# A change to a kernel

A Trainium2 kernel in raw Bass. Each change is traced through the code before it is run; then its result is given, and at the end why.

## The inputs

From the reference program:

~~~python
kernel_name = 'mk_cond_seq_d1_seqx_r4_d685b3'
~~~

The reference program's inputs, by name, type and shape:

~~~text
x: float32 [8, 256, 288]
cond_1152: float32 [8, 288]
L0_cond_w_mod: float32 [288, 1728]
L0_cond_b_mod: float32 [1728]
L0_cond_w_qkv: float32 [288, 864]
L0_cond_b_qkv: float32 [864]
L0_cond_g_q: float32 [18]
L0_cond_g_k: float32 [18]
L0_cond_w_proj: float32 [288, 288]
L0_cond_b_proj: float32 [288]
L0_cond_w1: float32 [288, 1152]
L0_cond_b1: float32 [1152]
L0_cond_w2: float32 [1152, 288]
L0_cond_b2: float32 [288]
~~~

## The kernel

This version passes the check below. Parts that the changes do not touch are left out, as marked.

~~~python
from contextlib import ExitStack
import concourse.bass as bass
from concourse import mybir
F32 = mybir.dt.float32
F32R = mybir.dt.float32r
I32 = mybir.dt.int32
ACT = mybir.ActivationFunctionType
ALU = mybir.AluOpType
AX = mybir.AxisListType
P = 128
SEQS, SEQ, H = 8, 256, 288
NH = 16
HD = H // NH
MLP = 4 * H
TILES = SEQ // P
UNITS = NH // 2
GROUPS = NH // 4
FT = MLP // P
MU = (FT + 1) // 2
TAIL = H - 2 * P
TAIL3 = 3 * TAIL
STACK = TAIL3 + 2
ZW = 2 * P + TAIL3
OW = ZW + 2 * P
KM = H // 3
HALF = 64
SHIFT = 3 * HD
SROWS = SHIFT + 1
VW = 32
NMOD = 6 * H
EPS = 1e-6
SCORE_BOUND = 60.0
W_QKV, W_PROJ, W_1 = 0, 3 * H, 4 * H
W_ALL = 4 * H + MLP
QK = 2 * H
def dit_block(nc, x, condT, w_mod, b_mod, w_qkv, b_qkv, g_q, g_k, w_proj, b_proj, w1, b1, w2, b2,
# ... lines 37 to 39 left out
    with ExitStack() as ctx:
        def sb(name, shape, dt=F32):
            return ctx.enter_context(nc.sbuf_tensor(name, shape, dt))
        def sem(name):
            return ctx.enter_context(nc.semaphore(name))
# ... lines 45 to 54 left out
        def carve(start, *shape):
            size = shape[0] * shape[1]
            return arena[:, start:start + size].rearrange("p (u n) -> p u n", u=shape[0]), start + size
# ... lines 58 to 65 left out
        qk_norm, at = carve(at, 2, QK)
        q_gained, at = carve(at, 2, H)
        hidden, at = carve(at, 2, 2 * SEQ)
# ... lines 69 to 80 left out
        xs_hi = [sb(f"xs_hi_{n}", [P, 2, SEQ], F32R) for n in ("qkv", "mlp")]
        xs_lo = [sb(f"xs_lo_{n}", [P, 2, SEQ], F32R) for n in ("qkv", "mlp")]
        xs_tail = [sb(f"xs_tail_{n}", [STACK, SEQ], F32R) for n in ("qkv", "mlp")]
# ... lines 84 to 86 left out
        qk_stack = sb("qk_stack", [P, TILES, 2, NH, HALF], F32R)
        qT = sb("qT", [P, UNITS, SEQ], F32R)
        kT = sb("kT", [P, UNITS, SEQ], F32R)
        v_ext = sb("v_ext", [P, TILES, NH, VW])
        hid_hi = sb("hid_hi", [P, 2, 2 * SEQ], F32R)
        hid_lo = sb("hid_lo", [P, 2, 2 * SEQ], F32R)
        ident = sb("ident", [P, P])
        ident_r = sb("ident_r", [P, P], F32R)
# ... lines 95 to 99 left out
        mod_cur = [sb(f"mod_cur_{n}", [P, 2, 3]) for n in ("qkv", "mlp")]
# ... lines 101 to 104 left out
        bound = sb("bound", [P, 1])
        flag = sb("flag", [P, 1], I32)
        minus_half = sb("minus_half", [P, 2 * NH])
        ln_stats = sb("ln_stats", [P, TILES, 6])
        ln_mv = sb("ln_mv", [P, TILES, 2])
        ln_var = sb("ln_var", [P, TILES])
        ln_rstd = sb("ln_rstd", [P, TILES])
        qk_sum = sb("qk_sum", [P, 2 * NH])
        qk_var = sb("qk_var", [P, 2 * NH])
        qk_rstd = sb("qk_rstd", [P, 2 * NH])
        o_recip = sb("o_recip", [P, NH])
        neg_max = sb("neg_max", [P, TILES, NH])
        shiftT = sb("shiftT", [NH, SEQ])
        psum = ctx.enter_context(nc.psum_tensor("psum", [P, 8, 512], F32))
        hidden_bank = (2, 5)
# ... lines 120 to 130 left out
        both = ("qkv", "mlp")
# ... lines 132 to 136 left out
        s_modc = [sem(f"mod_copied_{n}") for n in both]
        s_zT = [sem(f"z_transposed_{n}") for n in both]
        s_xv = [sem(f"x_modulated_{n}") for n in both]
        s_round = [sem(f"x_rounded_{n}") for n in both]
        s_xs = [sem(f"x_split_{n}") for n in both]
        s_qkv = sem("qkv_done")
        s_sq, s_v = sem("squares_done"), sem("v_read")
        s_qsum, s_qvar, s_qrstd = sem("square_sums_done"), sem("qk_variance"), sem("qk_rstd_ready")
        s_qkn, s_qg = sem("qk_normalised"), sem("q_gained_ready")
        s_qround, s_stack = sem("qk_rounded"), sem("qk_stack_ready")
        s_st, s_stq, s_stk = sem("stack_tile_done"), sem("q_stack_transposed"), sem("k_stack_transposed")
        s_qT, s_kT = sem("qT_written"), sem("kT_written")
        s_score, s_exp = sem("scores_done"), sem("exp_done")
# ... lines 150 to 153 left out
        s_proj, s_pg, s_x2 = sem("proj_done"), sem("proj_gated"), sem("x2_ready")
        s_x2c = sem("x2_handed_on")
        s_up, s_gelu = sem("mlp_up_done"), sem("gelu_done")
        s_hround, s_hs, s_down = sem("hidden_rounded"), sem("hidden_split"), sem("mlp_down_done")
        s_yg, s_y, s_out = sem("mlp_gated"), sem("y_ready"), sem("y_stored")
        s_ms, s_mx = sem("shift_scores_done"), sem("shift_maxima_done")
        s_mT, s_mc, s_md = sem("maxima_transposed"), sem("maxima_copied"), sem("shift_rows_written")
        block = ctx.enter_context(nc.Block())
        def passes(engine, body):
            body(0, True, False)
            body(1, True, True)
            with engine.Fori(2, SEQS - 1) as p:
                body(p, True, True)
            body(SEQS - 1, False, True)
# ... lines 168 to 177 left out
        def _(sp):
            def row(v):
                return v.rearrange("(o n) -> o n", o=1)
            sp.dma_start(cond[:, :, :], condT.rearrange("(k p) b -> p k b", p=KM)).then_inc(s_cond, 16)
            for i, g in enumerate((g_q, g_k)):
                sp.dma_start(g_both[:, i, :], row(g).broadcast_to((P, HD))).then_inc(s_g, 16)
            sp.dma_start(x_ln[:, :, :], x_seqs[0]).then_inc(s_x, 16)
            sp.dma_start(raw_mod[0:KM, :, :], w_mod.rearrange("(k p) n -> p k n", p=KM)).then_inc(s_modraw, 16)
            sp.dma_start(raw_mod[KM:KM + 1, 2, :], row(b_mod)).then_inc(s_modraw, 16)
            for w, b, c, s in ((w_qkv, b_qkv, W_QKV, s_qkvraw), (w_proj, b_proj, W_PROJ, s_wraw), (w1, b1, W_1, s_wraw)):
                n = w.shape[1]
                sp.dma_start(raw_w[:, 0:2, c:c + n], w[0:2 * P, :].rearrange("(k p) n -> p k n", p=P)).then_inc(s, 16)
                for r in range(3):
                    sp.dma_start(raw_w[r * TAIL:(r + 1) * TAIL, 2, c:c + n], w[2 * P:H, :]).then_inc(s, 16)
                for r in range(2):
                    sp.dma_start(raw_w[TAIL3 + r:TAIL3 + r + 1, 2, c:c + n], row(b)).then_inc(s, 16)
            sp.dma_start(raw_w2, w2.rearrange("(k p) n -> p k n", p=P)).then_inc(s_w2raw, 16)
            for r in range(2):
                sp.dma_start(gate2[r:r + 1, :], row(b2)).then_inc(s_w2raw, 16)
            sp.wait_ge(s_gate, 1)
            sp.dma_start(gate_scratch, gate_rows[:, :, :].rearrange("b g f -> b (g f)")).then_inc(s_stored, 16)
            sp.wait_ge(s_stored, 16)
            sp.wait_ge(s_flag, 1)
            needs_shift = sp.value_load(flag[0:1, 0:1], min_val=0, max_val=1)
            sp.wait_ge(s_wrest, 3)
            def body(p, more, prev):
                with sp.If(needs_shift > 0):
                    sp.wait_ge(s_mc, p + 1)
                    for j in range(2):
                        at_row = HALF * j + SHIFT
                        sp.dma_start(qT[at_row:at_row + 1, :, :].bitcast(F32),
                                     shiftT[UNITS * j:UNITS * (j + 1), :]).then_inc(s_md, 16)
                if more:
                    sp.wait_ge(s_z[0], p + 1)
                    sp.dma_start(x_ln[:, :, :], x_seqs[p + 1]).then_inc(s_x, 16)
                sp.wait_ge(s_x2, p * TILES)
                sp.dma_start(x_res[:, :, :], x_seqs[p]).then_inc(s_xres, 16)
                sp.wait_ge(s_pg, p * TILES)
                sp.dma_start(gate1[:, 0, :], gate_scratch[bass.ds(p, 1), 0:H].broadcast_to((P, H))).then_inc(s_g1, 16)
                if prev:
                    mlp_io(p - 1)
            def mlp_io(m):
                sp.wait_ge(s_yg, m * TILES)
                sp.dma_start(gate2[:, :], gate_scratch[bass.ds(m, 1), H:2 * H].broadcast_to((P, H))).then_inc(s_g2, 16)
                sp.wait_ge(s_y, m * TILES + TILES)
                sp.dma_start(out_seqs[m], y[:, :, :]).then_inc(s_out, 16)
            passes(sp, body)
            mlp_io(SEQS - 1)
            sp.wait_ge(s_out, 16 * SEQS)
        @block.gpsimd
        def _(pool):
            nc.gpsimd.memset(ident[:, :], 0.0).then_inc(s_ident0, 1)
            nc.gpsimd.memset(minus_half[:, :], -0.5).then_inc(s_const, 1)
            pool.wait_ge(s_ident0, 1)
            nc.gpsimd.affine_select(out=ident[:, :], in_=ident[:, :], compare_op=ALU.not_equal, fill=1.0, base=0,
                                    pattern=[[-1, P]], channel_multiplier=1).then_inc(s_ident, 1)
            def power(s_in, s_result, dst, src, n):
                pool.wait_ge(s_in, n)
                nc.gpsimd.tensor_tensor(dst, src, minus_half[:, 0:src.shape[1]], ALU.pow).then_inc(s_result, 1)
            def ln_power(which, n):
                power(s_var[which], s_rstd[which], ln_rstd[:, :], ln_var[:, :], n + 1)
            def copy_mod(which, n):
                pool.wait_ge(s_mod, 1)
                pool.wait_ge(s_xv[which], 3 * n)
                nc.gpsimd.tensor_copy(mod_cur[which][:, :, :], mod_all[:, 2 * which:2 * which + 2, :, n]).then_inc(s_modc[which], 1)
            def qk_gain(q, t):
                n = q * TILES + t
                power(s_qvar, s_qrstd, qk_rstd[:, :], qk_var[:, :], n + 1)
                pool.wait_ge(s_qkn, n + 1)
                nc.gpsimd.tensor_tensor(
                    q_gained[:, t, :].rearrange("p (h d) -> p h d", d=HD),
                    qk_norm[:, t, 0:H].rearrange("p (h d) -> p h d", d=HD),
                    gain[:, :].rearrange("p (o d) -> p o d", o=1).broadcast_to((P, NH, HD)), ALU.mult).then_inc(s_qg, 1)
            pool.wait_ge(s_const, 2)
            ln_power(0, 0)
            copy_mod(0, 0)
            pool.wait_ge(s_gain, 1)
            qk_gain(0, 0)
            qk_gain(0, 1)
            done = 0
            def step(ins):
                nonlocal done
                done += 1
                ins.then_inc(s_pstep, 1)
# ... lines 262 to 287 left out
            def body(p, more, prev):
                if more:
                    ln_power(0, p + 1)
                    copy_mod(0, p + 1)
                    qk_gain(p + 1, 0)
                    qk_gain(p + 1, 1)
                ln_power(1, p)
                copy_mod(1, p)
            passes(pool, body)
        @block.tensor
        def _(pe):
            pe.wait_ge(s_silu, 1)
            pe.wait_ge(s_modraw, 32)
            def mod_product(dst, lhs, rhs):
                for k in range(3):
                    rows = KM + (k == 2)
                    last = nc.tensor.matmul(dst, lhs(k, rows), rhs(k, rows), start=(k == 0), stop=(k == 2))
                return last
# ... lines 306 to 318 left out
            def ln_transpose(which, n, j):
                pe.wait_ge(s_z[which], n + 1)
                rows = P if j < 2 else TAIL3
                for t in range(TILES):
                    last = nc.tensor.transpose(psum[0:rows, 6 + j % 2, t * P:(t + 1) * P],
                                               z[:, t, j * P:j * P + rows], ident[:, :])
                last.then_inc(s_zT[which], 1)
            def qkv(q, t):
                pe.wait_ge(s_xs[0], 3 * q + 3)
                tok = slice(t * P, (t + 1) * P)
                for c in range(3):
                    last = dense(pe, psum[:, 3 * t + c, 0:H], lambda k: xs_hi[0][:, k, tok],
                                 lambda k: xs_lo[0][:, k, tok], xs_tail[0][:, tok],
                                 slice(W_QKV + c * H, W_QKV + (c + 1) * H), False)
                last.then_inc(s_qkv, 1)
            def stack_transpose(q, t, first):
                pe.wait_ge(s_stack, q * TILES + t + 1)
                for i in range(2):
                    n = 2 * t + i
                    for c, s_done, s_read in ((0, s_stq, s_qT), (1, s_stk, s_kT)):
                        if not (first and n == 0):
                            pe.wait_ge(s_read, 4 * q + n)
                        for k in range(4):
                            u = 4 * i + k
                            last = nc.tensor.matmul(
                                psum[:, 6 + c, k * P:(k + 1) * P],
                                qk_stack[:, t, c, 2 * u:2 * u + 2, :].rearrange("p h r -> p (h r)"),
                                ident_r[:, :], start=True, stop=True)
                        last.then_inc(s_done, 1)
            def scores(p, u):
                if u >= 2:
                    pe.wait_ge(s_exp, UNITS * p + u - 1)
                two = 2 * (u % 2)
                for kt in range(TILES):
                    for j in range(2):
                        rows = slice(HALF * j, HALF * j + SROWS)
                        last = nc.tensor.matmul(psum[:, two + j, kt * SEQ:(kt + 1) * SEQ],
                                                kT[rows, u, kt * P:(kt + 1) * P], qT[rows, u, :],
                                                start=True, stop=True)
                last.then_inc(s_score, 1)
# ... lines 359 to 381 left out
            def project(p, t):
                pe.wait_ge(s_ostack, 4 * p + 4)
                dense(pe, psum[:, 6 + t, 0:H], lambda k: o_stack[:, t, k * P:(k + 1) * P],
                      lambda k: o_stack[:, t, (2 + k) * P:(3 + k) * P], o_tail[:, t * P:(t + 1) * P],
                      slice(W_PROJ, W_PROJ + H), False).then_inc(s_proj, 1)
            def unit_tiles(i):
                return range(2 * i, min(2 * i + 2, FT))
            def up(m, i):
                if i >= 2:
                    pe.wait_ge(s_gelu, MU * m + i - 1)
                for f in unit_tiles(i):
                    last = dense(pe, psum[:, hidden_bank[i % 2], (f % 2) * SEQ:(f % 2 + 1) * SEQ],
                                 lambda k: xs_hi[1][:, k, :], lambda k: xs_lo[1][:, k, :], xs_tail[1][:, :],
                                 slice(W_1 + f * P, W_1 + (f + 1) * P), True)
                last.then_inc(s_up, 1)
            def down(m, i):
                pe.wait_ge(s_hs, MU * m + i + 1)
                for t in range(TILES):
                    if i == 0:
                        nc.tensor.matmul(psum[:, t, 0:H], ones_r[:, :], b2_rows[:, :], start=True, stop=False)
                    for f in unit_tiles(i):
                        tok = slice((f % 2) * SEQ + t * P, (f % 2) * SEQ + (t + 1) * P)
                        for n, (a, w) in enumerate(((hid_hi, w2_hi), (hid_hi, w2_lo), (hid_lo, w2_hi))):
                            last = nc.tensor.matmul(psum[:, t, 0:H], a[:, i % 2, tok], w[:, f, :],
                                                    start=False, stop=(f == FT - 1 and n == 2))
                last.then_inc(s_down, 1)
            def mlp(m, after_qkv):
                pe.wait_ge(s_xs[1], 3 * m + 3)
                if after_qkv:
                    pe.wait_ge(s_v, (m + 2) * TILES + TILES)
                up(m, 0)
                up(m, 1)
                if after_qkv:
                    pe.wait_ge(s_qkn, (m + 2) * TILES + TILES)
                for i in range(MU):
                    down(m, i)
                    if i + 2 < MU:
                        up(m, i + 2)
            pe.wait_ge(s_mod, 1)
            pe.wait_ge(s_ident, 1)
            ln_transpose(0, 0, 0)
            ln_transpose(0, 0, 1)
            pe.wait_ge(s_xv[0], 1)
            ln_transpose(0, 0, 2)
            pe.wait_ge(s_wqkv, 1)
            pe.wait_ge(s_gate, 1)
            qkv(0, 0)
            qkv(0, 1)
            pe.wait_ge(s_xv[0], 3)
            pe.wait_ge(s_const, 2)
            stack_transpose(0, 0, True)
            stack_transpose(0, 1, True)
            pe.wait_ge(s_flag, 1)
            needs_shift = pe.value_load(flag[0:1, 0:1], min_val=0, max_val=1)
            def body(p, more, prev):
                pe.wait_ge(s_qT, 4 * p + 4)
                pe.wait_ge(s_kT, 4 * p + 4)
                pe.wait_ge(s_v, p * TILES + TILES)
# ... lines 440 to 494 left out
                project(p, 1)
                if prev:
                    mlp(p - 1, more)
                if more:
                    pe.wait_ge(s_pg, p * TILES + TILES)
                    stack_transpose(p + 1, 0, True)
                    stack_transpose(p + 1, 1, True)
                    pe.wait_ge(s_qT, 4 * p + 8)
                    pe.wait_ge(s_kT, 4 * p + 8)
                else:
                    pe.wait_ge(s_pg, p * TILES + TILES)
                ln_transpose(1, p, 0)
                ln_transpose(1, p, 1)
# ... lines 508 to 515 left out
        def _(act):
            act.wait_ge(s_cond, 16)
            nc.scalar.activation(cond_tanh[:, :, :], cond[:, :, :], ACT.Tanh, scale=0.5).then_inc(s_tanh, 1)
            def modulate(which, n, j):
                xv = (xv_qkv, xv_mlp)[which]
                rows = P if j < 2 else TAIL3
                act.wait_ge(s_zT[which], 3 * n + j + 1)
                act.wait_ge(s_modc[which], n + 1)
                act.wait_ge(s_xs[which], 3 * n)
                nc.scalar.activation(xv[0:rows, j, :], psum[0:rows, 6 + j % 2, 0:SEQ], ACT.Identity,
                                     bias=mod_cur[which][0:rows, 0, j:j + 1],
                                     scale=mod_cur[which][0:rows, 1, j:j + 1]).then_inc(s_xv[which], 1)
            def qkv_read(q, t):
                act.wait_ge(s_qkv, q * TILES + t + 1)
                act.wait_ge(s_qsum, q * TILES)
                nc.scalar.activation(squares[:, t, :].rearrange("p (c n) -> p c n", c=2),
                                     psum[:, 3 * t:3 * t + 2, 0:H], ACT.Square).then_inc(s_sq, 1)
                act.wait_ge(s_pv, q * GROUPS)
                nc.scalar.activation(v_ext[:, t, :, 0:HD], psum[:, 3 * t + 2, 0:H].rearrange("p (h d) -> p h d", d=HD),
                                     ACT.Copy).then_inc(s_v, 1)
            def q_read(q, t):
                for i in range(2):
                    act.wait_ge(s_stq, 4 * q + 2 * t + i + 1)
                    act.wait_ge(s_score, UNITS * q)
                    nc.scalar.activation(qT[:, 4 * i:4 * i + 4, t * P:(t + 1) * P],
                                         psum[:, 6, :].rearrange("p (u n) -> p u n", u=4), ACT.Copy).then_inc(s_qT, 1)
            def exp(p, u):
                act.wait_ge(s_score, UNITS * p + u + 1)
                act.wait_ge(s_pv, GROUPS * p + u // 2 - 1 if u >= 4 else GROUPS * p)
                nc.scalar.activation(prob[:, u % 4, :].rearrange("p (c n) -> p c n", c=2),
                                     psum[:, 2 * (u % 2):2 * (u % 2) + 2, :], ACT.Exp).then_inc(s_exp, 1)
            def o_read(p, t):
                act.wait_ge(s_oback, p * TILES + t + 1)
                act.wait_ge(s_proj, p * TILES)
                nc.scalar.activation(o_stack[:, t, :], psum[:, 6, :], ACT.Copy).then_inc(s_ostack, 1)
                nc.scalar.activation(o_tail[0:TAIL3, t * P:(t + 1) * P], psum[0:TAIL3, 7, 0:P], ACT.Copy).then_inc(s_ostack, 1)
            def gelu(m, i):
                n = SEQ * len(range(2 * i, min(2 * i + 2, FT)))
                act.wait_ge(s_up, MU * m + i + 1)
                act.wait_ge(s_hs, MU * m + i - 1 if i >= 2 else MU * m)
                nc.scalar.activation(hidden[:, i % 2, 0:n], psum[:, hidden_bank[i % 2], 0:n],
                                     ACT.Gelu_apprx_tanh).then_inc(s_gelu, 1)
            for j in range(3):
                modulate(0, 0, j)
            act.wait_ge(s_const, 2)
            qkv_read(0, 0)
            qkv_read(0, 1)
            q_read(0, 0)
            q_read(0, 1)
            act.wait_ge(s_wrest, 3)
            def body(p, more, prev):
                for u in range(UNITS):
                    exp(p, u)
                    if more and u == 5:
                        modulate(0, p + 1, 0)
                        modulate(0, p + 1, 1)
                if more:
                    modulate(0, p + 1, 2)
                    qkv_read(p + 1, 0)
                o_read(p, 0)
                if more:
                    qkv_read(p + 1, 1)
                o_read(p, 1)
                if prev:
                    for i in range(MU):
                        gelu(p - 1, i)
                if more:
                    q_read(p + 1, 0)
                    q_read(p + 1, 1)
                for j in range(3):
                    modulate(1, p, j)
            passes(act, body)
# ... lines 588 to 590 left out
        def _(dve):
            done = 0
            def step(ins):
                nonlocal done
                done += 1
                ins.then_inc(s_setup, 1)
            def layernorm(which, n, src):
                for t in range(TILES):
                    last = nc.vector.bn_stats(ln_stats[:, t, :], src[:, t, :])
                last.then_inc(s_stats[which], 1)
                dve.wait_ge(s_gain, 1)
                dve.wait_ge(s_stats[which], n + 1)
                for t in range(TILES):
                    last = nc.vector.bn_aggr(ln_mv[:, t, :], ln_stats[:, t, :])
                last.then_inc(s_aggr[which], 1)
                dve.wait_ge(s_aggr[which], n + 1)
                nc.vector.tensor_scalar_add(ln_var[:, :], ln_mv[:, :, 1], EPS).then_inc(s_var[which], 1)
            def normalise(which, n, src):
                dve.wait_ge(s_rstd[which], n + 1)
                for t in range(TILES):
                    args = (ln_mv[:, t, 0:1], ln_rstd[:, t:t + 1], ALU.subtract, ALU.mult)
                    nc.vector.tensor_scalar(z[:, t, 0:H], src[:, t, :], *args)
                    last = nc.vector.tensor_scalar(
                        z[:, t, H:ZW].rearrange("p (r n) -> p r n", r=2),
                        src[:, t, 2 * P:H].rearrange("p (o n) -> p o n", o=1).broadcast_to((P, 2, TAIL)), *args)
                last.then_inc(s_z[which], 1)
            def split_x(which, n, j):
                xv, hi, lo, tail = (xv_qkv, xv_mlp)[which], xs_hi[which], xs_lo[which], xs_tail[which]
                dve.wait_ge(s_xv[which], 3 * n + j + 1)
                if j < 2:
                    nc.vector.tensor_copy(hi[:, j, :], xv[:, j, :]).then_inc(s_round[which], 1)
                    dve.wait_ge(s_round[which], 3 * n + j + 1)
                    nc.vector.tensor_tensor(lo[:, j, :], xv[:, j, :], hi[:, j, :], ALU.subtract).then_inc(s_xs[which], 1)
                else:
                    nc.vector.tensor_copy(tail[0:TAIL3, :], xv[0:TAIL3, 2, :]).then_inc(s_round[which], 1)
                    dve.wait_ge(s_round[which], 3 * n + 3)
                    low = slice(TAIL, 2 * TAIL)
                    nc.vector.tensor_tensor(tail[low, :], xv[low, 2, :], tail[low, :], ALU.subtract).then_inc(s_xs[which], 1)
            def heads(ap):
                return ap.rearrange("p (h d) -> p h d", d=HD)
            def qk_chain(q, t):
                n = q * TILES + t
                dve.wait_ge(s_sq, n + 1)
                nc.vector.tensor_reduce(qk_sum[:, :], heads(squares[:, t, :]), AX.X, ALU.add).then_inc(s_qsum, 1)
                dve.wait_ge(s_qsum, n + 1)
                nc.vector.tensor_scalar(qk_var[:, :], qk_sum[:, :], 1.0 / HD, EPS, ALU.mult, ALU.add).then_inc(s_qvar, 1)
                dve.wait_ge(s_qrstd, n + 1)
                for c in (1, 0):
                    last = nc.vector.tensor_tensor(
                        heads(qk_norm[:, t, c * H:(c + 1) * H]), heads(psum[:, 3 * t + c, 0:H]),
                        qk_rstd[:, c * NH:(c + 1) * NH].rearrange("p (h o) -> p h o", o=1).broadcast_to((P, NH, HD)), ALU.mult)
                last.then_inc(s_qkn, 1)
                dve.wait_ge(s_qkn, n + 1)
                dve.wait_ge(s_stk, 4 * q)
                for c in (1, 0):
                    if c == 0:
                        dve.wait_ge(s_qg, n + 1)
                    src = heads(qk_norm[:, t, H:QK] if c else q_gained[:, t, :])
                    step_to, low_at = (HD, 2 * HD) if c else (2 * HD, HD)
                    for r in range(2):
                        last = nc.vector.tensor_copy(qk_stack[:, t, c, :, r * step_to:r * step_to + HD], src)
                    last.then_inc(s_qround, 1)
                    dve.wait_ge(s_qround, 2 * n + 2 - c)
                    last = nc.vector.tensor_tensor(qk_stack[:, t, c, :, low_at:low_at + HD], src,
                                                   qk_stack[:, t, c, :, 0:HD], ALU.subtract)
                last.then_inc(s_stack, 1)
            def k_read(q, t):
                for i in range(2):
                    dve.wait_ge(s_stk, 4 * q + 2 * t + i + 1)
                    dve.wait_ge(s_score, UNITS * q)
                    nc.vector.tensor_copy(kT[:, 4 * i:4 * i + 4, t * P:(t + 1) * P],
                                          psum[:, 7, :].rearrange("p (u n) -> p u n", u=4)).then_inc(s_kT, 1)
            def attn_read(p, g):
                dve.wait_ge(s_pv, GROUPS * p + g + 1)
                dve.wait_ge(s_oT, p * TILES)
                nc.vector.tensor_copy(attn[:, g, :], psum[:, 4 + g % 2, 0:SEQ]).then_inc(s_attn, 1)
            def o_normalise(p, t):
                n = p * TILES + t
                of_head = psum[:, 6 + t, :].rearrange("p (h d) -> p h d", d=VW)
                dve.wait_ge(s_oT, n + 1)
                nc.vector.reciprocal(o_recip[:, :], of_head[:, :, HD]).then_inc(s_recip, 1)
                dve.wait_ge(s_recip, n + 1)
                nc.vector.tensor_tensor(heads(o_norm[:, t, :]), of_head[:, :, 0:HD],
                                        o_recip[:, :].rearrange("p (h o) -> p h o", o=1).broadcast_to((P, NH, HD)),
                                        ALU.mult).then_inc(s_on, 1)
            def o_split_tile(p, t):
                n = p * TILES + t
                dve.wait_ge(s_on, n + 1)
                dve.wait_ge(s_oback, p * TILES)
                nc.vector.tensor_copy(o_split[:, t, 0:H], o_norm[:, t, :])
                nc.vector.tensor_copy(o_split[:, t, H + TAIL:ZW], o_norm[:, t, 2 * P:H]).then_inc(s_oround, 1)
                dve.wait_ge(s_oround, n + 1)
                nc.vector.tensor_tensor(o_split[:, t, ZW:OW], o_norm[:, t, 0:2 * P], o_split[:, t, 0:2 * P], ALU.subtract)
                nc.vector.tensor_tensor(o_split[:, t, H:H + TAIL], o_norm[:, t, 2 * P:H], o_split[:, t, 2 * P:H],
                                        ALU.subtract).then_inc(s_os, 1)
            def residual(p, t):
                n = p * TILES + t
                dve.wait_ge(s_proj, n + 1)
                dve.wait_ge(s_g1, 16 * (p + 1))
                dve.wait_ge(s_x2c, p)
                nc.vector.tensor_tensor(x2[:, t, :], psum[:, 6 + t, 0:H], gate1[:, 0, :], ALU.mult).then_inc(s_pg, 1)
                dve.wait_ge(s_pg, n + 1)
                dve.wait_ge(s_xres, 16 * (p + 1))
                nc.vector.tensor_tensor(x2[:, t, :], x2[:, t, :], x_res[:, t, :], ALU.add).then_inc(s_x2, 1)
            def split_hidden(m, i):
                n = SEQ * len(range(2 * i, min(2 * i + 2, FT)))
                dve.wait_ge(s_gelu, MU * m + i + 1)
                dve.wait_ge(s_down, MU * m + i - 1 if i >= 2 else MU * m)
                nc.vector.tensor_copy(hid_hi[:, i % 2, 0:n], hidden[:, i % 2, 0:n]).then_inc(s_hround, 1)
                dve.wait_ge(s_hround, MU * m + i + 1)
                nc.vector.tensor_tensor(hid_lo[:, i % 2, 0:n], hidden[:, i % 2, 0:n], hid_hi[:, i % 2, 0:n],
                                        ALU.subtract).then_inc(s_hs, 1)
            def output(m):
                dve.wait_ge(s_down, MU * m + MU)
                dve.wait_ge(s_g2, 16 * (m + 1))
                dve.wait_ge(s_x2c, m + 1)
                dve.wait_ge(s_out, 16 * m)
                for t in range(TILES):
                    nc.vector.tensor_tensor(y[:, t, :], psum[:, t, 0:H], gate2[:, :], ALU.mult).then_inc(s_yg, 1)
                    dve.wait_ge(s_yg, m * TILES + t + 1)
                    nc.vector.tensor_tensor(y[:, t, :], y[:, t, :], x2_prev[:, t, :], ALU.add).then_inc(s_y, 1)
# ... lines 712 to 771 left out
            dve.wait_ge(s_setup, done)
            nc.vector.tensor_copy(w_tail[TAIL3:TAIL3 + 1, 0:3 * H], raw_w[TAIL3:TAIL3 + 1, 2, 0:3 * H]).then_inc(s_wqkv, 1)
            for j in range(3):
                split_x(0, 0, j)
            for t in range(TILES):
                qk_chain(0, t)
            k_read(0, 0)
            k_read(0, 1)
            dve.wait_ge(s_wrest, 3)
            needs_shift = dve.value_load(flag[0:1, 0:1], min_val=0, max_val=1)
            def body(p, more, prev):
# ... lines 783 to 810 left out
                    o_normalise(p, t)
                    o_split_tile(p, t)
                if more:
                    qk_chain(p + 1, 0)
                if prev:
                    split_hidden(p - 1, 0)
                if more:
                    qk_chain(p + 1, 1)
                if prev:
                    split_hidden(p - 1, 1)
                residual(p, 0)
                if prev:
                    split_hidden(p - 1, 2)
                residual(p, 1)
                dve.wait_ge(s_x2, p * TILES + TILES)
                layernorm(1, p, x2)
                if prev:
                    split_hidden(p - 1, 3)
                if more:
                    dve.wait_ge(s_zT[0], 3 * (p + 2))
                else:
                    dve.wait_ge(s_zT[0], 3 * (p + 1))
                normalise(1, p, x2)
                if prev:
                    split_hidden(p - 1, 4)
                    output(p - 1)
                dve.wait_ge(s_x2, p * TILES + TILES)
                dve.wait_ge(s_y, p * TILES)
                nc.vector.tensor_copy(x2_prev, x2).then_inc(s_x2c, 1)
                if more:
                    k_read(p + 1, 0)
                    k_read(p + 1, 1)
                if prev:
                    dve.wait_ge(s_up, MU * p)
                for j in range(3):
                    split_x(1, p, j)
# ... lines 847 to 850 left out
def kernel(x, cond_1152, L0_cond_w_mod, L0_cond_b_mod, L0_cond_w_qkv, L0_cond_b_qkv, L0_cond_g_q, L0_cond_g_k,
# ... lines 852 to 861 left out
    for name, a in arrays.items():
        a = np.ascontiguousarray(a)
        feeds[f"in_{name}"] = a
        args.append(nc.dram_tensor(f"in_{name}", a.shape, mybir.dt.from_np(a.dtype), kind="ExternalInput").ap())
    args.append(nc.dram_tensor("gate_scratch", (SEQS, 2 * H), F32, kind="Internal").ap())
    args.append(nc.dram_tensor("out_0", x.shape, F32, kind="ExternalOutput").ap())
# ... lines 868 to 871 left out
~~~

## The check

Each version is built for the chip and then run in the instruction-level simulator with its race detector on. The run must end, and the outputs must be finite and agree with the reference within bounds. A version can fail by a data race, a semaphore race, a deadlock, NaN or inf, wrong values, a read of memory that it has not written, or a refusal by the build. The simulator fills memory that was never written with NaN and refuses most reads of bytes that still belong to an earlier tile. The race detector takes semaphore waits and drains, with what follows from them, as order. Queue order serves between TensorE's matmuls and transposes, except in the row-tile case below; on another engine it does not order a compute instruction's write after an earlier compute instruction's read, whatever the distance. It also counts as data races, when nothing orders them, two engines on one PSUM bank and 32-partition quadrant, reads included; two matmuls from different row tiles of one tiling mode into one bank and quadrant; and two Pool instructions in which different Q7 cores both read or both write the same 16 partitions, the cores being counted from each operand's start partition. A wait on an engine's compute instruction covers its earlier compute instructions. Most reads of SBUF or PSUM bytes last written under another tensor's name are refused, padding included.

## Change 1, to the kernel above

~~~diff
--- before.py
+++ after.py
@@ -30,6 +30,8 @@
 NMOD = 6 * H
 EPS = 1e-6
 SCORE_BOUND = 60.0
+RSQRT_MAGIC = float(0x5F3759DF)
+RSQRT_STEPS = 12
 W_QKV, W_PROJ, W_1 = 0, 3 * H, 4 * H
 W_ALL = 4 * H + MLP
 QK = 2 * H
@@ -105,13 +107,16 @@
         bound = sb("bound", [P, 1])
         flag = sb("flag", [P, 1], I32)
         minus_half = sb("minus_half", [P, 2 * NH])
+        three_halves = sb("three_halves", [P, 2 * NH])
         ln_stats = sb("ln_stats", [P, TILES, 6])
         ln_mv = sb("ln_mv", [P, TILES, 2])
         ln_var = sb("ln_var", [P, TILES])
         ln_rstd = sb("ln_rstd", [P, TILES])
         qk_sum = sb("qk_sum", [P, 2 * NH])
-        qk_var = sb("qk_var", [P, 2 * NH])
-        qk_rstd = sb("qk_rstd", [P, 2 * NH])
+        qk_var = sb("qk_var", [P, TILES, 2 * NH])
+        qk_half = sb("qk_half", [P, 2 * NH])
+        qk_square = sb("qk_square", [P, 2 * NH])
+        qk_rstd = sb("qk_rstd", [P, TILES, 2 * NH])
         o_recip = sb("o_recip", [P, NH])
         neg_max = sb("neg_max", [P, TILES, NH])
         shiftT = sb("shiftT", [NH, SEQ])
@@ -137,11 +142,11 @@
         s_modc = [sem(f"mod_copied_{n}") for n in both]
         s_zT = [sem(f"z_transposed_{n}") for n in both]
         s_xv = [sem(f"x_modulated_{n}") for n in both]
-        s_round = [sem(f"x_rounded_{n}") for n in both]
         s_xs = [sem(f"x_split_{n}") for n in both]
         s_qkv = sem("qkv_done")
         s_sq, s_v = sem("squares_done"), sem("v_read")
         s_qsum, s_qvar, s_qrstd = sem("square_sums_done"), sem("qk_variance"), sem("qk_rstd_ready")
+        s_newton = sem("newton_step")
         s_qkn, s_qg = sem("qk_normalised"), sem("q_gained_ready")
         s_qround, s_stack = sem("qk_rounded"), sem("qk_stack_ready")
         s_st, s_stq, s_stk = sem("stack_tile_done"), sem("q_stack_transposed"), sem("k_stack_transposed")
@@ -154,7 +159,7 @@
         s_proj, s_pg, s_x2 = sem("proj_done"), sem("proj_gated"), sem("x2_ready")
         s_x2c = sem("x2_handed_on")
         s_up, s_gelu = sem("mlp_up_done"), sem("gelu_done")
-        s_hround, s_hs, s_down = sem("hidden_rounded"), sem("hidden_split"), sem("mlp_down_done")
+        s_hs, s_down = sem("hidden_split"), sem("mlp_down_done")
         s_yg, s_y, s_out = sem("mlp_gated"), sem("y_ready"), sem("y_stored")
         s_ms, s_mx = sem("shift_scores_done"), sem("shift_maxima_done")
         s_mT, s_mc, s_md = sem("maxima_transposed"), sem("maxima_copied"), sem("shift_rows_written")
@@ -227,6 +232,7 @@
         @block.gpsimd
         def _(pool):
             nc.gpsimd.memset(ident[:, :], 0.0).then_inc(s_ident0, 1)
+            nc.gpsimd.memset(three_halves[:, :], 1.5)
             nc.gpsimd.memset(minus_half[:, :], -0.5).then_inc(s_const, 1)
             pool.wait_ge(s_ident0, 1)
             nc.gpsimd.affine_select(out=ident[:, :], in_=ident[:, :], compare_op=ALU.not_equal, fill=1.0, base=0,
@@ -240,9 +246,28 @@
                 pool.wait_ge(s_mod, 1)
                 pool.wait_ge(s_xv[which], 3 * n)
                 nc.gpsimd.tensor_copy(mod_cur[which][:, :, :], mod_all[:, 2 * which:2 * which + 2, :, n]).then_inc(s_modc[which], 1)
+            def qk_rsqrt(q, t):
+                n = q * TILES + t
+                steps = n * RSQRT_STEPS
+                var, r = qk_var[:, t, :], qk_rstd[:, t, :]
+                pool.wait_ge(s_qvar, n + 1)
+                pool.wait_ge(s_qkn, n)
+                nc.gpsimd.tensor_tensor(qk_half[:, :], var, minus_half[:, :], ALU.mult)
+                nc.gpsimd.tensor_scalar(r.bitcast(I32), var.bitcast(I32), -0.5, RSQRT_MAGIC, ALU.mult, ALU.add).then_inc(s_newton, 1)
+                for i in range(3):
+                    pool.wait_ge(s_newton, steps + 4 * i + 1)
+                    nc.gpsimd.tensor_tensor(qk_square[:, :], r, r, ALU.mult).then_inc(s_newton, 1)
+                    pool.wait_ge(s_newton, steps + 4 * i + 2)
+                    nc.gpsimd.tensor_tensor(qk_square[:, :], qk_square[:, :], qk_half[:, :], ALU.mult).then_inc(s_newton, 1)
+                    pool.wait_ge(s_newton, steps + 4 * i + 3)
+                    nc.gpsimd.tensor_tensor(qk_square[:, :], qk_square[:, :], three_halves[:, :], ALU.add).then_inc(s_newton, 1)
+                    pool.wait_ge(s_newton, steps + 4 * i + 4)
+                    last = nc.gpsimd.tensor_tensor(r, r, qk_square[:, :], ALU.mult)
+                    if i < 2:
+                        last.then_inc(s_newton, 1)
+                last.then_inc(s_qrstd, 1)
             def qk_gain(q, t):
                 n = q * TILES + t
-                power(s_qvar, s_qrstd, qk_rstd[:, :], qk_var[:, :], n + 1)
                 pool.wait_ge(s_qkn, n + 1)
                 nc.gpsimd.tensor_tensor(
                     q_gained[:, t, :].rearrange("p (h d) -> p h d", d=HD),
@@ -252,8 +277,9 @@
             ln_power(0, 0)
             copy_mod(0, 0)
             pool.wait_ge(s_gain, 1)
-            qk_gain(0, 0)
-            qk_gain(0, 1)
+            for t in range(TILES):
+                qk_rsqrt(0, t)
+                qk_gain(0, t)
             done = 0
             def step(ins):
                 nonlocal done
@@ -289,7 +315,9 @@
                 if more:
                     ln_power(0, p + 1)
                     copy_mod(0, p + 1)
+                    qk_rsqrt(p + 1, 0)
                     qk_gain(p + 1, 0)
+                    qk_rsqrt(p + 1, 1)
                     qk_gain(p + 1, 1)
                 ln_power(1, p)
                 copy_mod(1, p)
@@ -522,9 +550,16 @@
                 act.wait_ge(s_zT[which], 3 * n + j + 1)
                 act.wait_ge(s_modc[which], n + 1)
                 act.wait_ge(s_xs[which], 3 * n)
-                nc.scalar.activation(xv[0:rows, j, :], psum[0:rows, 6 + j % 2, 0:SEQ], ACT.Identity,
-                                     bias=mod_cur[which][0:rows, 0, j:j + 1],
-                                     scale=mod_cur[which][0:rows, 1, j:j + 1]).then_inc(s_xv[which], 1)
+                if which == 0:
+                    act.wait_ge(s_qkv, TILES * n)
+                else:
+                    act.wait_ge(s_up, MU * n)
+                high = xs_hi[which][:, j, :] if j < 2 else xs_tail[which][0:TAIL3, :]
+                for dst in (xv[0:rows, j, :], high):
+                    last = nc.scalar.activation(dst, psum[0:rows, 6 + j % 2, 0:SEQ], ACT.Identity,
+                                                bias=mod_cur[which][0:rows, 0, j:j + 1],
+                                                scale=mod_cur[which][0:rows, 1, j:j + 1])
+                last.then_inc(s_xv[which], 1)
             def qkv_read(q, t):
                 act.wait_ge(s_qkv, q * TILES + t + 1)
                 act.wait_ge(s_qsum, q * TILES)
@@ -533,6 +568,16 @@
                 act.wait_ge(s_pv, q * GROUPS)
                 nc.scalar.activation(v_ext[:, t, :, 0:HD], psum[:, 3 * t + 2, 0:H].rearrange("p (h d) -> p h d", d=HD),
                                      ACT.Copy).then_inc(s_v, 1)
+            def qk_high(q, t):
+                n = q * TILES + t
+                act.wait_ge(s_qkn, n + 1)
+                act.wait_ge(s_stk, 4 * q)
+                for c, src, places in ((1, qk_norm[:, t, H:QK], slice(0, 2)), (0, q_gained[:, t, :], slice(0, 3, 2))):
+                    if c == 0:
+                        act.wait_ge(s_qg, n + 1)
+                    nc.scalar.activation(qk_stack[:, t, c, :, 0:SHIFT].rearrange("p h (r d) -> p h r d", r=3)[:, :, places, :],
+                                         src.rearrange("p (h o d) -> p h o d", o=1, d=HD).broadcast_to((P, NH, 2, HD)),
+                                         ACT.Copy).then_inc(s_qround, 1)
             def q_read(q, t):
                 for i in range(2):
                     act.wait_ge(s_stq, 4 * q + 2 * t + i + 1)
@@ -553,13 +598,17 @@
                 n = SEQ * len(range(2 * i, min(2 * i + 2, FT)))
                 act.wait_ge(s_up, MU * m + i + 1)
                 act.wait_ge(s_hs, MU * m + i - 1 if i >= 2 else MU * m)
-                nc.scalar.activation(hidden[:, i % 2, 0:n], psum[:, hidden_bank[i % 2], 0:n],
-                                     ACT.Gelu_apprx_tanh).then_inc(s_gelu, 1)
+                act.wait_ge(s_down, MU * m + i - 1 if i >= 2 else MU * m)
+                for dst in (hidden, hid_hi):
+                    last = nc.scalar.activation(dst[:, i % 2, 0:n], psum[:, hidden_bank[i % 2], 0:n], ACT.Gelu_apprx_tanh)
+                last.then_inc(s_gelu, 1)
             for j in range(3):
                 modulate(0, 0, j)
             act.wait_ge(s_const, 2)
             qkv_read(0, 0)
             qkv_read(0, 1)
+            qk_high(0, 0)
+            qk_high(0, 1)
             q_read(0, 0)
             q_read(0, 1)
             act.wait_ge(s_wrest, 3)
@@ -576,8 +625,15 @@
                 if more:
                     qkv_read(p + 1, 1)
                 o_read(p, 1)
-                if prev:
-                    for i in range(MU):
+                if more:
+                    qk_high(p + 1, 0)
+                if prev:
+                    gelu(p - 1, 0)
+                    gelu(p - 1, 1)
+                if more:
+                    qk_high(p + 1, 1)
+                if prev:
+                    for i in range(2, MU):
                         gelu(p - 1, i)
                 if more:
                     q_read(p + 1, 0)
@@ -618,39 +674,34 @@
                 xv, hi, lo, tail = (xv_qkv, xv_mlp)[which], xs_hi[which], xs_lo[which], xs_tail[which]
                 dve.wait_ge(s_xv[which], 3 * n + j + 1)
                 if j < 2:
-                    nc.vector.tensor_copy(hi[:, j, :], xv[:, j, :]).then_inc(s_round[which], 1)
-                    dve.wait_ge(s_round[which], 3 * n + j + 1)
                     nc.vector.tensor_tensor(lo[:, j, :], xv[:, j, :], hi[:, j, :], ALU.subtract).then_inc(s_xs[which], 1)
                 else:
-                    nc.vector.tensor_copy(tail[0:TAIL3, :], xv[0:TAIL3, 2, :]).then_inc(s_round[which], 1)
-                    dve.wait_ge(s_round[which], 3 * n + 3)
                     low = slice(TAIL, 2 * TAIL)
                     nc.vector.tensor_tensor(tail[low, :], xv[low, 2, :], tail[low, :], ALU.subtract).then_inc(s_xs[which], 1)
             def heads(ap):
                 return ap.rearrange("p (h d) -> p h d", d=HD)
-            def qk_chain(q, t):
+            def qk_variance(q, t):
                 n = q * TILES + t
+                dve.wait_ge(s_qvar, n)
                 dve.wait_ge(s_sq, n + 1)
                 nc.vector.tensor_reduce(qk_sum[:, :], heads(squares[:, t, :]), AX.X, ALU.add).then_inc(s_qsum, 1)
                 dve.wait_ge(s_qsum, n + 1)
-                nc.vector.tensor_scalar(qk_var[:, :], qk_sum[:, :], 1.0 / HD, EPS, ALU.mult, ALU.add).then_inc(s_qvar, 1)
+                dve.wait_ge(s_qrstd, n - t)
+                nc.vector.tensor_scalar(qk_var[:, t, :], qk_sum[:, :], 1.0 / HD, EPS, ALU.mult, ALU.add).then_inc(s_qvar, 1)
+            def qk_normalise(q, t):
+                n = q * TILES + t
                 dve.wait_ge(s_qrstd, n + 1)
-                for c in (1, 0):
+                dve.wait_ge(s_stack, n - t)
+                for c, s_done in ((1, None), (0, s_qkn)):
                     last = nc.vector.tensor_tensor(
                         heads(qk_norm[:, t, c * H:(c + 1) * H]), heads(psum[:, 3 * t + c, 0:H]),
-                        qk_rstd[:, c * NH:(c + 1) * NH].rearrange("p (h o) -> p h o", o=1).broadcast_to((P, NH, HD)), ALU.mult)
+                        qk_rstd[:, t, c * NH:(c + 1) * NH].rearrange("p (h o) -> p h o", o=1).broadcast_to((P, NH, HD)), ALU.mult)
                 last.then_inc(s_qkn, 1)
-                dve.wait_ge(s_qkn, n + 1)
-                dve.wait_ge(s_stk, 4 * q)
-                for c in (1, 0):
-                    if c == 0:
-                        dve.wait_ge(s_qg, n + 1)
+            def qk_low(q, t):
+                n = q * TILES + t
+                dve.wait_ge(s_qround, 2 * n + 2)
+                for c, low_at in ((1, 2 * HD), (0, HD)):
                     src = heads(qk_norm[:, t, H:QK] if c else q_gained[:, t, :])
-                    step_to, low_at = (HD, 2 * HD) if c else (2 * HD, HD)
-                    for r in range(2):
-                        last = nc.vector.tensor_copy(qk_stack[:, t, c, :, r * step_to:r * step_to + HD], src)
-                    last.then_inc(s_qround, 1)
-                    dve.wait_ge(s_qround, 2 * n + 2 - c)
                     last = nc.vector.tensor_tensor(qk_stack[:, t, c, :, low_at:low_at + HD], src,
                                                    qk_stack[:, t, c, :, 0:HD], ALU.subtract)
                 last.then_inc(s_stack, 1)
@@ -696,8 +747,6 @@
                 n = SEQ * len(range(2 * i, min(2 * i + 2, FT)))
                 dve.wait_ge(s_gelu, MU * m + i + 1)
                 dve.wait_ge(s_down, MU * m + i - 1 if i >= 2 else MU * m)
-                nc.vector.tensor_copy(hid_hi[:, i % 2, 0:n], hidden[:, i % 2, 0:n]).then_inc(s_hround, 1)
-                dve.wait_ge(s_hround, MU * m + i + 1)
                 nc.vector.tensor_tensor(hid_lo[:, i % 2, 0:n], hidden[:, i % 2, 0:n], hid_hi[:, i % 2, 0:n],
                                         ALU.subtract).then_inc(s_hs, 1)
             def output(m):
@@ -773,8 +822,9 @@
             nc.vector.tensor_copy(w_tail[TAIL3:TAIL3 + 1, 0:3 * H], raw_w[TAIL3:TAIL3 + 1, 2, 0:3 * H]).then_inc(s_wqkv, 1)
             for j in range(3):
                 split_x(0, 0, j)
-            for t in range(TILES):
-                qk_chain(0, t)
+            for stage in (qk_variance, qk_normalise, qk_low):
+                for t in range(TILES):
+                    stage(0, t)
             k_read(0, 0)
             k_read(0, 1)
             dve.wait_ge(s_wrest, 3)
@@ -811,26 +861,32 @@
                     o_normalise(p, t)
                     o_split_tile(p, t)
                 if more:
-                    qk_chain(p + 1, 0)
+                    qk_variance(p + 1, 0)
+                    qk_variance(p + 1, 1)
+                    qk_normalise(p + 1, 0)
+                residual(p, 0)
+                residual(p, 1)
                 if prev:
                     split_hidden(p - 1, 0)
                 if more:
-                    qk_chain(p + 1, 1)
+                    qk_low(p + 1, 0)
+                    qk_normalise(p + 1, 1)
                 if prev:
                     split_hidden(p - 1, 1)
-                residual(p, 0)
-                if prev:
-                    split_hidden(p - 1, 2)
-                residual(p, 1)
                 dve.wait_ge(s_x2, p * TILES + TILES)
                 layernorm(1, p, x2)
                 if prev:
-                    split_hidden(p - 1, 3)
-                if more:
+                    split_hidden(p - 1, 2)
+                if more:
+                    qk_low(p + 1, 1)
                     dve.wait_ge(s_zT[0], 3 * (p + 2))
                 else:
                     dve.wait_ge(s_zT[0], 3 * (p + 1))
                 normalise(1, p, x2)
+                if prev:
+                    split_hidden(p - 1, 3)
+                if more:
+                    k_read(p + 1, 0)
                 if prev:
                     split_hidden(p - 1, 4)
                     output(p - 1)
@@ -838,7 +894,6 @@
                 dve.wait_ge(s_y, p * TILES)
                 nc.vector.tensor_copy(x2_prev, x2).then_inc(s_x2c, 1)
                 if more:
-                    k_read(p + 1, 0)
                     k_read(p + 1, 1)
                 if prev:
                     dve.wait_ge(s_up, MU * p)
~~~

### Trace

1. The diff, in order.
- Constants: `RSQRT_MAGIC`, `RSQRT_STEPS = 12`.
- Buffers: `three_halves`, `qk_half`, `qk_square` are new; `qk_var` and `qk_rstd` gain a TILES axis.
- Semaphores: `s_round` and `s_hround` go; `s_newton` arrives.
- Pool: a memset of 1.5; `qk_rsqrt` replaces the `power` call in `qk_gain`; both call sites change.
- Scalar: `modulate` also writes `xs_hi`/`xs_tail`; `qk_high` writes the high parts of `qk_stack`; `gelu` also writes `hid_hi`; the body order changes.
- Vector: `split_x` and `split_hidden` keep only the subtraction; `qk_chain` becomes `qk_variance`, `qk_normalise`, `qk_low`; in the body, residuals move up and `k_read(p + 1, 0)` moves ahead of `split_hidden(p - 1, 4)`.
- TensorE and SP: untouched.

2. Does the Newton count match 12? The seed increments `s_newton` once, then i=0 gives 4, i=1 gives 4, i=2 gives 3: 12 in all. The waits at `steps + 4*i + 1..4` see 1 to 4, 5 to 8, 9 to 12. `qk_half` has no increment, but it precedes the seed, so the first wait covers it. Every dependent Pool pair has a wait.

3. Is the arithmetic right? `qk_half` is -0.5·var; r² times that plus 1.5, times r, is the Newton step. The seed is computed on int32 bits through fp32, rounding by some tens of units near 1.6e9, harmless for a seed. Three steps bring the error to about fp32 level. Inputs are positive because of EPS. The operands are all in SBUF, legal for Pool.

4. Reuse of Pool buffers: for n, `pool.wait_ge(s_qkn, n)` means normalise n-1 finished, which itself waited `s_qrstd` n, the end of the previous Newton chain. So `qk_half`, `qk_square` and `qk_rstd[:, t]` have no pending reader. `three_halves` is written before the `minus_half` memset that increments `s_const`, and Pool waits `s_const` 2 before use. The write of `qk_var[:, t]` is held by `dve.wait_ge(s_qrstd, n - t)`.

5. `modulate`'s new destination: `xs_hi[0]` and `xs_tail[0]` are read by `qkv(n-1, ·)`; `act.wait_ge(s_qkv, TILES * n)` closes that. For which=1, `act.wait_ge(s_up, MU * n)` covers the last up products. Vector's subtractions of n-1 are covered by `s_xs` 3n. The increment is on the second activation, which covers the first. Tail rows 0 to 95 hold high, then rows 32 to 63 become x minus high, as before.

6. `qk_high`: q slots 0 and 2 (`slice(0, 3, 2)`), k slots 0 and 1; the low parts go at HD and 2·HD respectively, the old layout. `act.wait_ge(s_stk, 4 * q)` covers TensorE's reads for q-1, the q transposes being earlier on that queue. `qk_norm` is rewritten only after `s_stack` 2q, which follows `s_qround` and so Scalar's and Pool's reads of q-1. `qk_low` waits `s_qround` 2n+2, both writes.

7. `gelu` into `hid_hi`: slot i%2 was last read by `down(m, i-2)` and, from the previous sequence, by the last downs; the new wait on `s_down` (MU·m+i-1, or MU·m) covers both. Reads by Vector are covered by `s_hs`.

8. PSUM banks: `qk_normalise(q, t)` reads banks 3t and 3t+1 after `s_qrstd`, which follows `s_sq`, so Scalar's Square is finished there. Up products (banks 2, 5) wait for `s_v`, down products (banks 0, 1) wait for `s_qkn` of both tiles. The early residuals read banks 6 and 7 after `s_proj`; stack transposes wait `s_pg`.

9. Setup progress: Vector does variance 0, 1, normalise 0, 1, low 0, 1. Pool's rsqrt 0 needs `s_qvar` 1, its gain 0 needs `s_qkn` 1, rsqrt 1 needs `s_qkn` 1. Scalar's `qk_high(0, 0)` needs `s_qkn` 1 and `s_qg` 1. Nothing waits on something later; the setup goes through.

10. Body p=0 (more, no prev): no split_hidden. Vector reaches `k_read(1, 0)` wanting `s_stk` 5 and 6. TensorE skips `mlp`, waits `s_pg` 2 (the residuals' products with `gate1` done), and runs `stack_transpose(1, 0, True)` once `s_stack` is 3, given by `qk_low(1, 0)`. It proceeds, and `s_stk` ends at 8.

11. Body p=1 (more and prev), m=0, MU = (9+1)//2 = 5. Early part: normalise(2,0), residuals, `split_hidden(0, 0)` after `gelu(0, 0)`; Scalar's `qk_high(2, 0)` before it needs only `s_qkn` 5 and `s_qg` 5. Then `qk_low(2, 0)`, `qk_normalise(2, 1)`, giving `s_qkn` 6, which lets TensorE leave `pe.wait_ge(s_qkn, (m + 2) * TILES + TILES)`. Splits 1, 2, 3 follow as up and down alternate. `s_hs` reaches 4.

12. Next on Vector is `k_read(p + 1, 0)`, here `k_read(2, 0)`, with `dve.wait_ge(s_stk, 4 * q + 2 * t + i + 1)` = 9. Who gives the ninth `s_stk`? Only `stack_transpose(2, 0, ·)`, with two increments per tile. In TensorE's body it is printed after `mlp(p - 1, more)`. Where is TensorE? In `mlp(0, True)`, the loop `for i in range(MU)` reaches `down(0, 4)`, whose first line is `pe.wait_ge(s_hs, MU * m + i + 1)` = 5. The fifth `s_hs` is `split_hidden(0, 4)`, which Vector now issues after `k_read(2, 0)`. Vector waits for `s_stk` 9 with 8 present; TensorE waits for `s_hs` 5 with 4 present.

13. Can anything else break the cycle? Each engine takes its instructions in order, and a wait holds what follows on that queue. TensorE's omitted body lines precede `project(p, 1)`; the stack transposes for p+1 are printed once, after the MLP, and the diff does not touch them. Before the change `k_read(p + 1, 0)` stood after `output(p - 1)`, which itself waits for all the downs, so that order agreed with TensorE's.

14. Weighing: steps 2 to 8 found no unordered access and no illegal operand in the printed lines; parts of Vector's and TensorE's bodies are left out. The cycle of step 12 is met on every schedule in body p=1. The forecast is a hang: Vector and TensorE wait on each other, with Scalar, Pool and SP stalling behind them.

Verdict before the run: it deadlocks (chance of passing: 3 in 100).

### Result

The version deadlocked.

~~~text
DeadlockException: Deadlock detected!
simulate(): machine quiescent with 18 timeline(s) still parked — deadlock:
  Core 0: PE waits for DVE, DVE waits for PE.
  The program has branches, so an instruction said to be still to come may never run.
  Core 0: PE is stuck at I-1415 (Matmult, kernel.py:433): hidden_split (Sem177) is 4 and must be >= 5. DVE I-3465 (TensorTensor, kernel.py:750) would add 1, but comes 5 instructions after I-3458, where DVE is stuck; 15 more instructions would add to it.
  Core 0: DVE is stuck at I-3458 (EventSemaphore, just before kernel.py:712): k_stack_transposed (Sem157) is 8 and must be >= 9. PE I-1430 (Matmult, kernel.py:371) would add 1, but comes 14 instructions afte
~~~

## Trying a fix

Step 12 found this cycle: PE's `hidden_split` at 4 of 5 is `down(0, 4)`, and DVE's `k_stack_transposed` at 8 of 9 is `k_read(2, 0)`. The repair must issue `split_hidden(p - 1, 4)` first; placing the read directly behind it keeps it ahead of `output(p - 1)`.

~~~diff
--- before.py
+++ after.py
@@ -886,8 +886,9 @@
                 if prev:
                     split_hidden(p - 1, 3)
+                if prev:
+                    split_hidden(p - 1, 4)
                 if more:
                     k_read(p + 1, 0)
                 if prev:
-                    split_hidden(p - 1, 4)
                     output(p - 1)
                 dve.wait_ge(s_x2, p * TILES + TILES)
~~~

`split_hidden(p - 1, 4)` supplies the fifth `s_hs`, so `down` finishes and TensorE reaches the stack transposes, whose `s_pg` and `s_stack` counts are already given. `k_read(p + 1, 1)` still follows `output(p - 1)`, so a wait for the full `s_kT` count still covers its reads of banks 0 and 1. No count changes. The remaining risk is a second fault, likely in lines left out, that the deadlock hid. Chance of passing: 87 in 100.

The patched version passed the check.

The pass confirms that issuing `split_hidden(p - 1, 4)` before `k_read(p + 1, 0)` cures the deadlock and that no second fault was hidden; the patched version was not run on a chip. It adds no wait and gives up only the read's place ahead of the last split. The cause's "must issue `split_hidden(p - 1, 4)` first" is too strong: issuing all of `stack_transpose(2, 0, True)`, which gives the ninth and the tenth `s_stk` that `k_read(2, 0)` waits for, ahead of `down(0, 4)` on TensorE would break this cycle too.

## Why change 1 failed

The rule comes from the code's semaphore waits on in-order queues: a wait may not stand ahead of an instruction on its own queue that the awaited increment depends on, directly or through another engine. In the original kernel `k_read(p + 1, 0)` stood after `output(p - 1)`, so all splits came first.

A chip would likely hang too (not run): the debugging page of the Trainium skill lists an unsatisfiable set of semaphore waits as a cause of hangs.

The trace in hindsight. Step 12 decided it and holds. Step 11 has one false phrase, that `qk_high(2, 0)` "needs only `s_qkn` 5 and `s_qg` 5": it also has `act.wait_ge(s_stk, 4 * q)`, which is 8 and already met from p=0, so the conclusion stands. Step 4's use of `s_const` 2 and step 13's body order lean partly on left-out lines; the message settles the latter at the stuck pair. Step 13's phrase that TensorE's omitted body lines "precede `project(p, 1)`" is too broad: lines 508 to 515, after `ln_transpose(1, p, 1)`, are left out as well. They come after the printed stack transposes, so the conclusion stands. The patched version passed with the Newton chain and the Scalar high-part writes unchanged; that supports steps 2 to 8, for the simulator's check only.

To carry over. When a wait is moved earlier on one engine's queue, find the instruction that increments its semaphore, and check whether that instruction's own waits, or any wait ahead of it on its queue, depend, directly or through a further engine, on work now placed behind the moved wait.
